# A change to a kernel

A Trainium2 kernel in raw Bass. Each change is traced through the code before it is run; then its result is given, and at the end why.

## The inputs

From the reference program:

~~~python
kernel_name = 'mk_decoder_postln_d1_seqx_r4_9f4146'
~~~

The reference program's inputs, by name, type and shape:

~~~text
x: float32 [8, 512, 256]
ctx_1024: float32 [8, 512, 256]
fside_BxSxS2_0: float32 [8, 512, 512]
L0_attn_wq: float32 [256, 256]
L0_attn_bq: float32 [256]
L0_attn_wk: float32 [256, 256]
L0_attn_bk: float32 [256]
L0_attn_wv: float32 [256, 256]
L0_attn_bv: float32 [256]
L0_attn_wo: float32 [256, 256]
L0_attn_bo: float32 [256]
L0_attn_gamma: float32 [256]
L0_attn_beta: float32 [256]
L0_xattn_Wq: float32 [256, 256]
L0_xattn_bq: float32 [256]
L0_xattn_Wk: float32 [256, 256]
L0_xattn_bk: float32 [256]
L0_xattn_Wv: float32 [256, 256]
L0_xattn_bv: float32 [256]
L0_xattn_beta_risk: float32 []
L0_xattn_beta_prio: float32 []
L0_xattn_beta_impl: float32 []
L0_ffn_router_w: float32 [8, 256]
L0_ffn_w1: float32 [8, 1024, 256]
L0_ffn_b1: float32 [8, 1024]
L0_ffn_w2: float32 [8, 256, 1024]
L0_ffn_b2: float32 [8, 256]
~~~

## The kernel

This version passes the check below. Parts that the changes do not touch are left out, as marked.

~~~python
from contextlib import ExitStack
import concourse.bass as bass
from concourse import mybir
F32 = mybir.dt.float32
BF16 = mybir.dt.bfloat16
FP16 = mybir.dt.float16
I32 = mybir.dt.int32
U32 = mybir.dt.uint32
ALU = mybir.AluOpType
ACT = mybir.ActivationFunctionType
AX = mybir.AxisListType
P = 128
E = 256
ET = E // P
HEADS = 4
HT = 32
G = 16
D = 16
S = 512
NJ = S // P
B = 8
T = B * S
UNITS = T // P
QB = S // P
TERMS = 6
KROWS = TERMS * D
VW = 50
NE = 8
FF = 1024
FC = FF // P
REGION = T + P
XW = E + 2
TILES = (2 * T + NE * (P - 1)) // P + 1
TILES += -TILES % 4
DUMP = 2 * T
EPS = 1e-5
class Count:
    def __init__(self, base, mul, add):
        self.base, self.mul, self.add = base, mul, add
    def __add__(self, k):
        return Count(self.base, self.mul, self.add + k)
    def __sub__(self, k):
        return self + -k
    def __mul__(self, k):
        return Count(self.base, self.mul * k, self.add * k)
    __rmul__ = __mul__
def at(count):
    if not isinstance(count, Count):
        return count
    return count.add if isinstance(count.base, int) else count.base * count.mul + count.add
class Unit:
    def __init__(self, base, off, total=UNITS):
        self.base, self.off, self.total = base, off, total
        self.r = off % 4
        self.n = Count(base, 4, off)
        self.b = Count(base, 1, off // 4)
    def plus(self, k):
        return Unit(self.base, self.off + k, self.total)
    def fixed(self):
        return isinstance(self.base, int)
    def real(self):
        return not self.fixed() or 0 <= self.off < self.total
    def among_first(self, k):
        return self.fixed() and self.off < k
    def first(self):
        return self.among_first(1)
def build_decoder(nc, a, out):
    ctx = ExitStack()
    with ctx:
        def sb(name, shape, dt):
            return ctx.enter_context(nc.sbuf_tensor("b_" + name, shape, dt))
        def ps(name, shape, dt):
            return ctx.enter_context(nc.psum_tensor("p_" + name, shape, dt))
        def sem(name):
            return ctx.enter_context(nc.semaphore("s_" + name))
        sorted_x = nc.dram_tensor("sorted_x", (NE * REGION + P, XW), F32).ap()
        results = nc.dram_tensor("results", (2 * T + P, E), F32).ap()
        x2_dram = nc.dram_tensor("x2_dram", (UNITS, P, E), F32).ap()
        identf = sb("identf", [P, P], F32)
        identb = sb("identb", [P, P], BF16)
        before = sb("before", [P, P], BF16)
        onesb = sb("onesb", [P, P], BF16)
        iota8 = sb("iota8", [P, NE], F32)
        ids = sb("ids", [P, 2], F32)
        half = sb("half", [P, 1], F32)
# ... lines 86 to 94 left out
        arena2 = sb("arena2", [P, NE * FC * E], F32)
        arena1 = sb("arena1", [P, NE * ET * FF], F32)
        arenaf = sb("arenaf", [P, 2 * ET * FF], F32)
        carved = {"b_arena2": 0, "b_arena1": 0, "b_arenaf": 0}
        def carve(words, arena=arena2):
            carved[arena.name] += words
            return arena[:, carved[arena.name] - words:carved[arena.name]]
        def square(t):
            return t.rearrange("p (e n) -> p e n", e=ET)
# ... lines 104 to 107 left out
        w2 = arena2[:, :].rearrange("p (e c n) -> p e c n", e=NE, c=FC)
        wqkv = square(carve(ET * 3 * E, arena1))
        bqkv = carve(3 * E, arena1)
        q32 = carve(3 * E, arena1)
        xq = carve(G * TERMS * D // 2, arena1).bitcast(BF16).rearrange("p (g a d) -> p g a d", g=G, a=TERMS)
        xk = carve(G * TERMS * D // 2, arena1).bitcast(BF16).rearrange("p (g a d) -> p g a d", g=G, a=TERMS)
        xv = carve(G * VW // 2, arena1).bitcast(BF16).rearrange("p (g w) -> p g w", g=G)
        xt = carve(4 * E, arena1).rearrange("p (u e t) -> p u e t", u=4, e=ET)
        ct = carve(4 * E, arena1).rearrange("p (u e t) -> p u e t", u=4, e=ET)
        ks = [carve(HEADS * S // 2, arena1).bitcast(BF16) for _ in range(4)]
        vs = carve(4 * HEADS * NJ * VW // 2, arena1).bitcast(BF16).rearrange("p (u h w) -> p u h w", u=4, h=HEADS)
        wo = square(carve(ET * E, arenaf))
        wqx = square(carve(ET * E, arenaf))
        wkx = square(carve(ET * E, arenaf))
        wvx = square(carve(ET * E, arenaf))
        phs = carve(S, arenaf)
# ... lines 124 to 126 left out
        xin = sb("xin", [P, 4, E], F32)
        phi = sb("phi", [P, 4, S], F32)
# ... lines 129 to 151 left out
        pl = sb("pl", [P, 2, 2, XW], F32)
# ... lines 153 to 160 left out
        base = sb("base", [P, NE], F32)
# ... lines 162 to 165 left out
        w1 = arena1
        b1 = sb("b1", [P, NE * FC], F32)
        b2 = phi[:, :, :].rearrange("p u s -> p (u s)")
        pad = sb("pad", [P, XW], F32)
# ... lines 170 to 180 left out
        xg = sb("xg", [P, 4, XW], F32)
        w1f = arenaf[:, :].rearrange("p (a f) -> p a f", a=2)
        xgt = x1t, x2t
        hidden = [kx[:, 0:FC * P], kx[:, FC * P:2 * FC * P]]
        bw = sb("bw", [P, E], F32)
        yo = vx[:, 0:2 * E].rearrange("p (a e) -> p a e", a=2)
        res = phi[:, :, :]
        x2in = xin
        tot = arena2[:, 0:4 * E].rearrange("p (u e) -> p u e", u=4)
        fst = sb("fst", [P, 4, 6], F32)
        fmv = sb("fmv", [P, 4, 2], F32)
        fve = sb("fve", [P, 4], F32)
        frs = sb("frs", [P, 4], F32)
        fout = arena2[:, 4 * E:8 * E].rearrange("p (u e) -> p u e", u=4)
        pm = ps("pm", [P, 2, S], F32)
        pe_ = ps("pe", [P, 2, S], F32)
        pv = ps("pv", [P, 2, S], F32)
        pz = ps("pz", [P, 2, S], F32)
        def zb(bank):
            return pz[:, bank, :].bitcast(BF16)
        VEND = 2 * NJ * VW
# ... lines 202 to 206 left out
        s_k = sem("constants_made")
# ... lines 208 to 218 left out
        s_tr = sem("stack_transposed")
        s_stk = sem("stack_written")
        s_vs = [sem(f"values_moved{g}") for g in range(4)]
        s_mxq = sem("max_scores")
# ... lines 223 to 227 left out
        s_qkt = sem("exp_scores")
        s_exp = sem("exp_written")
        s_lo = sem("low_written")
        s_pv = sem("values_summed")
# ... lines 232 to 248 left out
        s_vt = sem("vx_done")
# ... lines 250 to 261 left out
        s_x2d = [sem(f"x2_stored{g}") for g in range(2)]
# ... lines 263 to 270 left out
        s_w1 = sem("w1_loaded")
        s_w2 = sem("w2_loaded")
        s_b = sem("expert_biases_loaded")
        s_pad = sem("pad_steps")
        s_padd = sem("pads_written")
# ... lines 276 to 281 left out
        s_fh = sem("hidden_banks")
        s_fg = sem("gelu_banks")
        s_fy = sem("expert_out")
        s_fb = sem("bias_weighted")
        s_fo = sem("result_written")
        s_fs = sem("results_scattered")
        s_rl = [sem(f"results_loaded{g}") for g in range(4)]
        s_ra = sem("results_added")
        s_ln = sem("last_ln_steps")
        s_lr = sem("last_rstd")
        s_ly = sem("output_written")
        s_lo_ = [sem(f"output_stored{g}") for g in range(4)]
        block = ctx.enter_context(nc.Block())
        loads = [
            (wqkv[:], a["wqkv"]), (wo[:], a["wo"]), (wqx[:], a["wqx"]), (wkx[:], a["wkx"]), (wvx[:], a["wvx"]),
            (rw[:], a["rw"]), (bqkv[:], a["bqkv"].partition_broadcast(P)), (bo[:], a["bo"].partition_broadcast(P)),
            (gamma[:], a["gamma"].partition_broadcast(P)), (beta[:], a["beta"].partition_broadcast(P)),
            (bvx[:], a["bvx"].partition_broadcast(P)), (bqx[:], a["bqx"]), (bkx[:], a["bkx"]),
# ... lines 300 to 303 left out
        NLOADS = 16 * len(loads)
        NCONST = 16
        STACKS = [8, 11, 12, 13]
        LEADS = dict(front=3, peak=2, row=1, soft=0, attn=-1, cross=-2, route=-3)
        def stages(i):
            return {name: Unit(i.base[name] if i.looped else 0, i.off + lead) for name, lead in LEADS.items()}
        class Iteration:
            def __init__(self, base, off):
                self.base, self.off, self.looped = base, off, base is not None
        def own(eng, b, most=6):
            copy = eng.alloc_register(f"stage_base{nc.next_id()}")
            eng.reg_mov(copy, b)
            return eng.snap(copy, min_val=1, max_val=most)
        def run(eng, iteration):
            for n in range(-3, 4):
                iteration(stages(Iteration(None, n)), False)
            with eng.Fori(1, 7) as b:
                base = {name: own(eng, b) for name in LEADS}
                for r in range(4):
                    iteration(stages(Iteration(base, r)), r == 0)
            for n in range(28, 35):
                iteration(stages(Iteration(None, n)), n == 28)
        def run_tiles(eng, iteration):
            for n in range(-1, 4):
                iteration(Unit(0, n, TILES))
            with eng.Fori(1, TILES // 4 - 1) as b:
                base = own(eng, b, TILES // 4 - 2)
                for r in range(4):
                    iteration(Unit(base, r, TILES))
            for n in range(TILES - 4, TILES + 1):
                iteration(Unit(0, n, TILES))
        def run_last(eng, iteration):
            for n in range(4):
                iteration(Unit(0, n))
            with eng.Fori(1, UNITS // 4) as b:
                base = own(eng, b, UNITS // 4 - 1)
                for r in range(4):
                    iteration(Unit(base, r))
            iteration(Unit(0, UNITS))
        @block.sync
        def _(sp):
            with nc.allow_non_contiguous_dma(reason="bias columns"):
                for dst, src in loads:
                    sp.dma_start(dst, src).then_inc(s_w, 16)
            def load_t(u):
                if not u.real():
                    return
                if not (u.among_first(4)):
                    sp.wait_ge(s_vt, at(u.n - 3))
                sp.dma_start(xt[:, u.r], a["xt"][bass.ds(at(u.n), 1)].rearrange("o p e t -> p (o e) t")).then_inc(s_xt[u.r], 16)
                sp.dma_start(ct[:, u.r], a["ct"][bass.ds(at(u.n), 1)].rearrange("o p e t -> p (o e) t")).then_inc(s_xt[u.r], 16)
            def iteration(st_, _):
                load_t(st_["front"].plus(1))
                i = st_["soft"]
                if i.real():
                    if not (i.among_first(4)):
                        sp.wait_ge(s_ph, at(i.n - 3))
                    sp.dma_start(xin[:, i.r], a["x"][bass.ds(at(i.n), 1)].rearrange("o t e -> (o t) e")).then_inc(s_xp[i.r], 16)
                    sp.dma_start(phi[:, i.r], a["phi"][bass.ds(at(i.n), 1)].rearrange("o t e -> (o t) e")).then_inc(s_xp[i.r], 16)
                u = st_["route"]
                if u.real():
                    sp.wait_ge(s_x2, at(u.n + 1))
                    sp.dma_start(x2_dram[bass.ds(at(u.n), 1)].rearrange("o t e -> (o t) e"), pl[:, u.r % 2, 0, 0:E]).then_inc(s_x2d[u.r % 2], 16)
                u = st_["row"]
                if u.real():
                    sp.wait_ge(s_mrow, at(u.n + 1))
                    for t in range(3):
                        sp.dma_start(qs[u.r][KROWS + t:KROWS + t + 1, :].rearrange("o (m q) -> o m q", q=P),
                                     mrow[16 * t:16 * t + 16, :]).then_inc(s_mr[u.r], 16)
                u = st_["front"]
                if u.real():
                    sp.wait_ge(s_xv, at(u.n + 1))
                    sp.nop(nofuse=True)
                    if not (u.among_first(4)):
                        sp.wait_ge(s_pv, at(4 * u.n - 12))
                    for hh in range(HEADS):
                        for g4 in range(4):
                            sp.dma_start(vs[HT * g4:HT * g4 + HT, u.r, hh, :],
                                         xv[HT * hh:HT * hh + HT, 4 * g4:4 * g4 + 4, :].rearrange("p g w -> p (g w)")).then_inc(s_vs[u.r], 16)
            load_t(Unit(0, 0))
            run(sp, iteration)
            sp.wait_ge(s_pv, 4 * UNITS)
            for e in range(NE):
                sp.dma_start(w1[:, e * ET * FF:(e + 1) * ET * FF].rearrange("p (k f) -> p k f", k=ET), a["w1"][e]).then_inc(s_w1, 16)
            sp.dma_start(b1[:].rearrange("p (e c) -> p e c", e=NE), a["b1"]).then_inc(s_b, 16)
            sp.wait_ge(s_ph, UNITS)
            sp.dma_start(b2[:], a["b2"].partition_broadcast(P)).then_inc(s_b, 16)
            for e in range(NE):
                sp.dma_start(w2[:, e], a["w2"][e].rearrange("c p n -> p c n")).then_inc(s_w2, 16)
            def fetch(t):
                if not t.real():
                    return
                if not t.among_first(4):
                    sp.wait_ge(s_fs, at(16 * t.n - 48))
                row = sp.value_load(table[0:1, 0, bass.ds(at(t.n), 1)], min_val=0, max_val=NE * REGION)
                sp.dma_start(xg[:, t.r, :], sorted_x[bass.ds(row, P), :]).then_inc(s_fx[t.r], 16)
            sp.wait_ge(s_tab, 1)
            for g in range(2):
                sp.wait_ge(s_sc[g], 32 * UNITS // 2)
            sp.wait_ge(s_padd, 16 * (NE + 1))
            fetch(Unit(0, 0, TILES))
            run_tiles(sp, lambda t: fetch(t.plus(2)))
            def last(u):
                if u.real():
                    if not u.among_first(4):
                        sp.wait_ge(s_ln, at(4 * u.n - 15))
                    sp.dma_start(res[:, u.r], results[0:2 * T].rearrange("(u t c) e -> u t (c e)", t=P, c=2)[bass.ds(at(u.n), 1)]
                                 .rearrange("o t e -> (o t) e")).then_inc(s_rl[u.r], 16)
                    sp.dma_start(x2in[:, u.r], x2_dram[bass.ds(at(u.n), 1)].rearrange("o t e -> (o t) e")).then_inc(s_rl[u.r], 16)
            sp.wait_ge(s_fs, 16 * TILES)
            for g in range(2):
                sp.wait_ge(s_x2d[g], 16 * UNITS // 2)
            run_last(sp, last)
        @block.gpsimd
        def _(pool):
            for t, v in ((identf, 0.0), (identb, 0.0), (before, 1.0), (onesb, 1.0), (half, -0.5)):
                pool.memset(t[:], v).then_inc(s_k, 1)
            pool.memset(xv[:, :, 3 * D:3 * D + 1], 1.0).then_inc(s_k, 1)
            pool.memset(xv[:, :, 3 * D + 1:VW], 0.0).then_inc(s_k, 1)
            pool.memset(pad[:], 0.0).then_inc(s_k, 1)
            pool.iota(starts[:], [[REGION, NE]], base=0, channel_multiplier=0, allow_small_or_imprecise_dtypes=True)
            pool.iota(iotap[:], [[DUMP, 2]], base=0, channel_multiplier=1, allow_small_or_imprecise_dtypes=True)
            pool.iota(tiles[:], [[1, TILES]], base=0, channel_multiplier=0, allow_small_or_imprecise_dtypes=True)
            pool.iota(iota8[:], [[1, NE]], base=0, channel_multiplier=0, allow_small_or_imprecise_dtypes=True)
            pool.iota(cnt[:], [[REGION, NE]], base=0, channel_multiplier=0, allow_small_or_imprecise_dtypes=True)
            pool.iota(ids[:], [[1, 2]], base=0, channel_multiplier=2, allow_small_or_imprecise_dtypes=True).then_inc(s_k, 1)
            pool.wait_ge(s_k, NCONST - 3)
            for t in (identf, identb):
                pool.affine_select(out=t[:], in_=t[:], compare_op=ALU.not_equal, fill=1.0, base=0,
                                   pattern=[[-1, P]], channel_multiplier=1).then_inc(s_k, 1)
            pool.affine_select(out=before[:], in_=before[:], compare_op=ALU.is_ge, fill=0.0, base=-1,
                               pattern=[[1, P]], channel_multiplier=-1).then_inc(s_k, 1)
            pool.wait_ge(s_w, NLOADS)
            pool.wait_ge(s_k, NCONST)
            def rstd(which, ready, count, done):
                pool.wait_ge(ready, at(count))
                pool.tensor_tensor(rs[:, which:which + 1], ve[:, which:which + 1], half[:], ALU.pow).then_inc(done, 1)
            def iteration(st_, _):
                soft, attn, route = st_["soft"], st_["attn"], st_["route"]
                if route.real():
                    rstd(2, s_l5, 5 * route.n + 5, s_rs5)
                for k in range(16):
                    if k == 11 and attn.real():
                        rstd(0, s_l1, 4 * attn.n + 4, s_rs1)
                    if k == 14 and attn.real():
                        rstd(1, s_l2, 6 * attn.n + 6, s_rs2)
                    if soft.real():
                        hh, j = divmod(k, NJ)
                        c0 = (hh * NJ + j) * S
                        pool.wait_ge(s_exp, at(16 * soft.n + k + 1))
                        pool.tensor_tensor(low[:, c0:c0 + S], prob[:, c0:c0 + S], prob_hi[:, 2 * c0 + 1:2 * c0 + 2 * S:2],
                                           ALU.subtract).then_inc(s_lo, 1)
                    if k == 4 and attn.real():
                        pool.wait_ge(s_xp[attn.r], at(32 * attn.b + 32))
                        if not attn.first():
                            pool.wait_ge(s_x1, at(attn.n))
                        pool.tensor_tensor(xb[:, 0, :], xin[:, attn.r, :], bo[:], ALU.add).then_inc(s_xb, 1)
                        pool.tensor_tensor(xb[:, 1, :], xin[:, attn.r, :], beta[:], ALU.add).then_inc(s_xb, 1)
                    if k == 13 and route.real():
                        pool.wait_ge(s_rd, at(7 * route.n + 7))
                        pool.wait_ge(s_pl2, at(route.n + 1))
                        g = route.r % 2
                        pool.nop(nofuse=True)
                        for c in range(2):
                            pool.indirect_dma_start(sorted_x, bass.IndirectOffsetOnAxis(ap=slot[:, g, c:c + 1], axis=0),
                                                    pl[:, g, c, :], None, bounds_check=NE * REGION + P - 1).then_inc(s_sc[g], 16)
            run(pool, iteration)
            pool.wait_ge(s_pad, 3)
            for e in range(NE):
                pool.indirect_dma_start(sorted_x, bass.IndirectOffsetOnAxis(ap=padto[:, e:e + 1], axis=0),
                                        pad[:], None, bounds_check=NE * REGION + P - 1).then_inc(s_padd, 16)
            pool.dma_start(sorted_x[NE * REGION:NE * REGION + P, :], pad[:]).then_inc(s_padd, 16)
            def scatter(t):
                t = t.plus(-1)
                if t.real():
                    pool.wait_ge(s_fo, at(t.n + 1))
                    if not t.first():
                        pool.wait_ge(s_fs, at(16 * t.n))
                    pool.nop(nofuse=True)
                    pool.indirect_dma_start(results, bass.IndirectOffsetOnAxis(ap=xg[:, t.r, E + 1:E + 2].bitcast(U32), axis=0),
                                            yo[:, t.r % 2, :], None, bounds_check=2 * T + P - 1).then_inc(s_fs, 16)
            run_tiles(pool, scatter)
            def last(u):
                if u.real():
                    pool.wait_ge(s_rl[u.r], at(32 * u.b + 32))
                    pool.tensor_tensor(tot[:, u.r, :], res[:, u.r, 0:E], res[:, u.r, E:2 * E], ALU.add).then_inc(s_ra, 1)
                u = u.plus(-1)
                if u.real():
                    pool.wait_ge(s_ln, at(4 * u.n + 4))
                    pool.tensor_tensor(frs[:, u.r:u.r + 1], fve[:, u.r:u.r + 1], half[:], ALU.pow).then_inc(s_lr, 1)
            run_last(pool, last)
        @block.tensor
        def _(pe):
            pe.wait_ge(s_w, NLOADS)
            pe.wait_ge(s_k, NCONST)
            read = {}
            def bank(z, reader, count):
                if z in read:
                    pe.wait_ge(read[z][0], at(read[z][1]))
                read[z] = (reader, count)
# ... lines 504 to 607 left out
            def iteration(st_, entry):
                peak, soft = st_["peak"], st_["soft"]
                if entry:
                    read[0] = (s_l5, 5 * st_["cross"].plus(-1).n + 2)
                    read[1] = (s_vte, st_["peak"].plus(-1).n + 1)
                for k in range(16):
                    hh, j = divmod(k, NJ)
                    q0 = hh * S
                    if peak.real():
                        if k == 0:
                            pe.wait_ge(s_stk, at(4 * peak.n + 4))
                        if not (peak.first() and k < 2):
                            pe.wait_ge(s_red, at(16 * peak.n + k - 1))
                        nc.tensor.matmul(pm[:, k % 2, :], qs[peak.r][0:KROWS, q0 + j * P:q0 + j * P + P],
                                         ks[peak.r][0:KROWS, q0:q0 + S], start=True, stop=True).then_inc(s_mxq, 1)
                    if soft.real():
                        if k == 0:
                            pe.wait_ge(s_mr[soft.r], at(48 * soft.b + 48))
                        if not (soft.first() and k < 2):
                            pe.wait_ge(s_exp, at(16 * soft.n + k - 1))
                        nc.tensor.matmul(pe_[:, k % 2, :], ks[soft.r][0:KROWS + 3, q0 + j * P:q0 + j * P + P],
                                         qs[soft.r][0:KROWS + 3, q0:q0 + S], start=True, stop=True).then_inc(s_qkt, 1)
                    u = soft if k >= 6 else st_["attn"]
                    if u.real():
                        hv, c = divmod((k - 6) % 16, NJ)
                        if c == 0:
                            pe.wait_ge(s_lo, at(16 * u.n + 4 * hv + 4))
                            if hv == 0:
                                pe.wait_ge(s_vs[u.r], at(256 * u.b + 256))
                            if hv % 2 == 0 and not u.first():
                                pe.wait_ge(s_vsum, at(2 * u.n + hv // 2 - 1))
                            if hv == 0 and st_["row"].real():
                                pe.wait_ge(s_mrow, at(st_["row"].n + 1))
                            if hv == 2 and st_["route"].real():
                                pe.wait_ge(s_rd, at(7 * st_["route"].n + 5))
                        dst = pv[:, hv // 2, (hv % 2) * NJ * VW + c * VW:(hv % 2) * NJ * VW + c * VW + 3 * D + 1]
                        for jj in range(NJ):
                            p0 = (hv * NJ + jj) * S + c * P
                            v = vs[:, u.r, hv, jj * VW:jj * VW + 3 * D + 1]
                            nc.tensor.matmul(dst, prob_hi[:, 2 * p0 + 1:2 * p0 + 2 * P:2], v, start=jj == 0, stop=False)
                            last = nc.tensor.matmul(dst, low[:, p0:p0 + P], v, start=False, stop=jj == NJ - 1)
                        if c == NJ - 1:
                            last.then_inc(s_pv, 1)
                    side(k, st_)
# ... lines 652 to 690 left out
        def _(act):
# ... lines 692 to 694 left out
            def stack_evac(n, front, z):
                dst = (qs if n < 2 else ks)[front.r]
                h = n % 2
                act.wait_ge(s_tr, at(4 * front.n + n + 1))
                o = dst[0:KROWS, :].rearrange("p (h g s) -> p g h s", h=HEADS, g=G)[:, 8 * h:8 * h + 8]
                act.activation(o, zb(z)[0:KROWS, :].rearrange("p (g h s) -> p g h s", g=8, h=HEADS), ACT.Copy).then_inc(s_stk, 1)
            def side(k, st_):
# ... lines 702 to 775 left out
                if k == 11 and cross.real():
# ... lines 777 to 779 left out
                    act.activation(p5t[:], pz[:, 0, :].rearrange("p (j t) -> p j t", j=QB), ACT.Copy).then_inc(s_pte, 1)
            def iteration(st_, _):
                soft = st_["soft"]
                for k in range(16):
                    if soft.real():
                        hh, j = divmod(k, NJ)
                        c0 = (hh * NJ + j) * S
                        if j == 0 and not soft.first():
                            act.wait_ge(s_pv, at(4 * soft.n - 3 + hh))
                        act.wait_ge(s_qkt, at(16 * soft.n + k + 1))
                        act.activation(prob[:, c0:c0 + S], pe_[:, k % 2, :], ACT.Exp, scale=0.25).then_inc(s_exp, 1)
                    side(k, st_)
            run(act, iteration)
            act.wait_ge(s_tab, 1)
            act.wait_ge(s_b, 32)
            def tile(t):
                if not t.real():
# ... lines 797 to 802 left out
                        act.wait_ge(s_fh, at(2 * t.n + 1 + c // 4))
                    last = act.activation(hidden[t.r % 2][:, c * P:c * P + P], (pm, pe_)[t.r % 2][:, c // 4, (c % 4) * P:(c % 4) * P + P],
                                          ACT.Gelu, bias=b1[:, bass.ds(expert * FC + c, 1)])
                    if c % 4 == 3:
                        last.then_inc(s_fg, 1)
            run_tiles(act, tile)
            def last(u):
                u = u.plus(-1)
                if u.real():
                    act.wait_ge(s_ly, at(u.n + 1))
                    act.dma_start(out[bass.ds(at(u.n), 1)].rearrange("o t e -> (o t) e"), fout[:, u.r]).then_inc(s_lo_[u.r], 16)
            run_last(act, last)
            for g in range(4):
                act.wait_ge(s_lo_[g], 16 * UNITS // 4)
        @block.vector
        def _(dve):
            for g in range(4):
                dve.memset(ks[g][KROWS:KROWS + 3, :], 1.0).then_inc(s_k, 1)
            dve.wait_ge(s_w, NLOADS)
            dve.wait_ge(s_k, NCONST)
            dve.tensor_tensor(coef[:, 0:1], betas[:, 0:1], betas[:, 1:2], ALU.add).then_inc(s_c2, 1)
            dve.wait_ge(s_c2, 1)
            dve.tensor_scalar(coef[:, 1:2], coef[:, 0:1], betas[:, 2:3], 16.0, ALU.subtract, ALU.mult).then_inc(s_c2, 1)
            def groups(t):
                return t.rearrange("p (g d) -> p g d", g=G)
            def stats(src, w, s, n0):
                dve.wait_ge(s, at(n0))
                dve.bn_stats(st[:, w, :], src).then_inc(s, 1)
                dve.wait_ge(s, at(n0 + 1))
                dve.nop(nofuse=True)
                dve.bn_aggr(mv[:, w, :], st[:, w, :]).then_inc(s, 1)
                dve.wait_ge(s, at(n0 + 2))
                dve.tensor_scalar(ve[:, w:w + 1], mv[:, w, 1:2], EPS, None, ALU.add).then_inc(s, 1)
            def average(q, u):
                dve.wait_ge(s_pv, at(4 * u.n + 2 * q + 2))
                v = pv[:, q, 0:8 * VW].rearrange("p (a w) -> p a w", w=VW)
                dve.tensor_reduce(psums[:], v[:, :, 0:3 * D].rearrange("p a (t d) -> p a d t", t=3), AX.X, ALU.add)
                dve.reciprocal(prec[:], v[:, :, 3 * D]).then_inc(s_vsum, 1)
                dve.wait_ge(s_vsum, at(2 * u.n + q + 1))
                if q == 0 and not u.first():
                    dve.wait_ge(s_ctr, at(u.n))
                dve.tensor_tensor(cx[:, q * P:q * P + P].rearrange("p (a d) -> p a d", d=D), psums[:],
                                  prec[:].unsqueeze(2).to_broadcast([P, 8, D]), ALU.mult).then_inc(s_c, 1)
            def side(k, st_):
                front, peak, row, soft, attn = st_["front"], st_["peak"], st_["row"], st_["soft"], st_["attn"]
# ... lines 848 to 910 left out
                if k == 8 and route.real():
# ... lines 912 to 922 left out
                    dve.tensor_copy(topf[:], topi[:, 0:2]).then_inc(s_rc, 1)
                    dve.wait_ge(s_rc, at(c0 + 5))
                    for c in range(2):
                        dve.tensor_scalar(oh[:, c, :], iota8[:], topf[:, c:c + 1], None, ALU.is_equal).then_inc(s_rc, 1)
                    dve.wait_ge(s_rc, at(c0 + 7))
                    dve.tensor_tensor(chosen[:], oh[:, 0, :], oh[:, 1, :], ALU.add).then_inc(s_rc, 1)
                if k == 9 and front.real():
# ... lines 930 to 937 left out
                if k == 12 and route.real():
                    g = route.r % 2
                    c0 = 7 * route.n
                    dve.wait_ge(s_e2, at(route.n + 1))
                    dve.tensor_scalar(gate[:, 2:3], gate[:, 1:2], 1.0, None, ALU.add).then_inc(s_rd, 1)
                    dve.wait_ge(s_pf, at(route.n + 1))
                    dve.tensor_tensor(base[:], prefix, cnt[:], ALU.add).then_inc(s_rd, 1)
                    dve.wait_ge(s_rd, at(c0 + 2))
                    dve.reciprocal(pl[:, g, 0, E:E + 1], gate[:, 2:3]).then_inc(s_rd, 1)
                    for c in range(2):
                        last = dve.tensor_tensor_reduce(out=ohb[:, c, :], in0=oh[:, c, :], in1=base[:], scale=1.0, scalar=0.0,
                                                        op0=ALU.mult, op1=ALU.add, accum_out=slotf[:, c:c + 1])
                    last.then_inc(s_rd, 1)
                    dve.tensor_tensor(cnt[:], cnt[:], totals, ALU.add).then_inc(s_rd, 1)
                    dve.wait_ge(s_rd, at(c0 + 5))
                    dve.tensor_copy(slot[:, g, :], slotf[:])
                    dve.tensor_tensor(pl[:, g, 1, E:E + 1], gate[:, 1:2], pl[:, g, 0, E:E + 1], ALU.mult).then_inc(s_rd, 1)
                    dve.tensor_copy(pl[:, g, :, E + 1].bitcast(I32), ids[:]).then_inc(s_rd, 1)
                    dve.tensor_scalar(ids[:], ids[:], 2.0 * P, None, ALU.add)
                if k == 13 and attn.real():
                    c0 = 6 * attn.n
                    dve.wait_ge(s_rs1, at(attn.n + 1))
                    dve.tensor_scalar(z1[:], y1[:], mv[:, 0, 0:1], rs[:, 0:1], ALU.subtract, ALU.mult).then_inc(s_l2, 1)
                    dve.wait_ge(s_l2, at(c0 + 1))
                    dve.tensor_tensor(z1[:], z1[:], gamma[:], ALU.mult).then_inc(s_l2, 1)
                    dve.wait_ge(s_l2, at(c0 + 2))
                    dve.tensor_tensor(z1[:], z1[:], xb[:, 1, :], ALU.add).then_inc(s_l2, 1)
                    stats(z1[:], 1, s_l2, c0 + 3)
# ... lines 966 to 970 left out
                if k == 15 and cross.real():
                    dve.wait_ge(s_l5, at(5 * cross.n + 1))
                    dve.wait_ge(s_pv5, at(cross.n + 1))
                    dve.scalar_tensor_tensor(out=y2[:], in0=pz[:, 0, 0:E], scalar=sum5[:, 1:2], in1=x1[:, cross.r % 2, :],
                                             op0=ALU.mult, op1=ALU.add).then_inc(s_l5, 1)
                    stats(y2[:], 2, s_l5, 5 * cross.n + 2)
            def iteration(st_, _):
                peak = st_["peak"]
                for k in range(16):
                    if peak.real():
                        dve.wait_ge(s_mxq, at(16 * peak.n + k + 1))
                        dve.tensor_reduce(nmx[:, peak.r % 2, k:k + 1], pm[:, k % 2, :], AX.X, ALU.max, negate=True).then_inc(s_red, 1)
                    side(k, st_)
            run(dve, iteration)
            dve.wait_ge(s_rd, 7 * UNITS)
            dve.tensor_copy(pad[:, E + 1:E + 2].bitcast(I32), iotap[:, 1:2]).then_inc(s_pad, 1)
            dve.tensor_scalar(padf[:], cnt[:], iotap[:, 0:1], None, ALU.add).then_inc(s_pad, 1)
            dve.wait_ge(s_pad, 2)
            dve.tensor_copy(padto[:], padf[:]).then_inc(s_pad, 1)
            def step(n):
                dve.wait_ge(s_plan, n)
# ... lines 992 to 1017 left out
            step(n0 + 5)
            dve.tensor_scalar(table[:, 0, :], tabf[:, 2, :], float(NE * REGION), None, ALU.min).then_inc(s_tab, 1)
            dve.wait_ge(s_tab, 1)
            dve.wait_ge(s_w1, 16 * NE)
            dve.wait_ge(s_b, 32)
            def prepare(n):
                if not n.real():
                    return
                expert = dve.value_load(table[0:1, 1, bass.ds(at(n.n), 1)], min_val=0, max_val=NE - 1)
                if not n.among_first(2):
                    dve.wait_ge(s_fh, at(2 * n.n - 2))
                dve.tensor_copy(w1f[:, n.r % 2, :], w1[:, bass.ds(expert * (ET * FF), ET * FF)]).then_inc(s_fw, 1)
                dve.wait_ge(s_ft, at(n.n + 1))
                dve.tensor_copy(xgt[n.r % 2][:], pz[:, n.r % 2, 0:E].rearrange("p (e t) -> p e t", e=ET)).then_inc(s_fxt, 1)
            def tile(t):
                prepare(t.plus(1))
                o = t.plus(-1)
                if o.real():
                    expert = dve.value_load(table[0:1, 1, bass.ds(at(o.n), 1)], min_val=0, max_val=NE - 1)
                    w = xg[:, o.r, E:E + 1]
                    if not o.first():
                        dve.wait_ge(s_fo, at(o.n))
                    dve.tensor_scalar(bw[:], b2[:, bass.ds(expert * E, E)], w, None, ALU.mult).then_inc(s_fb, 1)
                    dve.wait_ge(s_fb, at(o.n + 1))
                    dve.wait_ge(s_fy, at(o.n + 1))
                    if not o.among_first(2):
                        dve.wait_ge(s_fs, at(16 * o.n - 16))
                    dve.scalar_tensor_tensor(out=yo[:, o.r % 2, :], in0=pv[:, o.r % 2, 0:E], scalar=w, in1=bw[:],
                                             op0=ALU.mult, op1=ALU.add).then_inc(s_fo, 1)
            run_tiles(dve, tile)
            def last(u):
                if u.real():
                    c0 = 4 * u.n
                    dve.wait_ge(s_ra, at(u.n + 1))
                    dve.wait_ge(s_rl[u.r], at(32 * u.b + 32))
                    dve.tensor_tensor(tot[:, u.r, :], tot[:, u.r, :], x2in[:, u.r, :], ALU.add).then_inc(s_ln, 1)
                    dve.wait_ge(s_ln, at(c0 + 1))
                    dve.bn_stats(fst[:, u.r, :], tot[:, u.r, :]).then_inc(s_ln, 1)
                    dve.wait_ge(s_ln, at(c0 + 2))
                    dve.nop(nofuse=True)
                    dve.bn_aggr(fmv[:, u.r, :], fst[:, u.r, :]).then_inc(s_ln, 1)
                    dve.wait_ge(s_ln, at(c0 + 3))
                    dve.tensor_scalar(fve[:, u.r:u.r + 1], fmv[:, u.r, 1:2], EPS, None, ALU.add).then_inc(s_ln, 1)
                u = u.plus(-1)
                if u.real():
                    dve.wait_ge(s_lr, at(u.n + 1))
                    if not u.among_first(4):
                        dve.wait_ge(s_lo_[u.r], at(16 * u.b))
                    dve.tensor_scalar(fout[:, u.r, :], tot[:, u.r, :], fmv[:, u.r, 0:1], frs[:, u.r:u.r + 1],
                                      ALU.subtract, ALU.mult).then_inc(s_ly, 1)
            run_last(dve, last)
    return nc
def kernel(**inputs):
    import numpy as np
    import concourse.bacc as bacc
    from concourse.bass_utils import run_bass_kernel_spmd
    def units_transposed(x):
        return x.reshape(UNITS, P, ET, P).transpose(0, 3, 2, 1)
    def weight(w):
        return w.reshape(ET, P, -1).transpose(1, 0, 2)
    g = {k: np.asarray(v) for k, v in inputs.items()}
    arrays = {
        "x": g["x"].reshape(UNITS, P, E),
        "xt": units_transposed(g["x"]),
        "ct": units_transposed(g["ctx_1024"]),
        "phi": g["fside_BxSxS2_0"].reshape(UNITS, P, S),
        "wqkv": weight(np.concatenate([g["L0_attn_wq"], g["L0_attn_wk"], g["L0_attn_wv"]], 1)),
        "bqkv": np.concatenate([g["L0_attn_bq"], g["L0_attn_bk"], g["L0_attn_bv"]]),
        "wo": weight(g["L0_attn_wo"]),
        "bo": g["L0_attn_bo"],
        "gamma": g["L0_attn_gamma"],
        "beta": g["L0_attn_beta"],
        "wqx": weight(g["L0_xattn_Wq"].T),
        "wkx": weight(g["L0_xattn_Wk"].T),
        "wvx": weight(g["L0_xattn_Wv"].T),
        "bqx": g["L0_xattn_bq"].reshape(ET, P).T,
        "bkx": g["L0_xattn_bk"].reshape(ET, P).T,
        "bvx": g["L0_xattn_bv"],
        "beta_risk": g["L0_xattn_beta_risk"].reshape(1),
        "beta_prio": g["L0_xattn_beta_prio"].reshape(1),
        "beta_impl": g["L0_xattn_beta_impl"].reshape(1),
        "rw": weight(g["L0_ffn_router_w"].T),
        "w1": g["L0_ffn_w1"].transpose(0, 2, 1).reshape(NE, ET, P, FF).transpose(0, 2, 1, 3),
        "b1": g["L0_ffn_b1"].reshape(NE, FC, P).transpose(2, 0, 1),
        "w2": g["L0_ffn_w2"].transpose(0, 2, 1).reshape(NE, FC, P, E),
        "b2": g["L0_ffn_b2"].reshape(NE * E),
    }
    nc = bacc.Bacc("TRN2", target_bir_lowering=False, num_devices=1)
    tensors, sent = {}, {}
    for name, x in arrays.items():
        sent[f"in_{name}"] = np.ascontiguousarray(x)
        tensors[name] = nc.dram_tensor(f"in_{name}", x.shape, mybir.dt.from_np(x.dtype), kind="ExternalInput").ap()
    out = nc.dram_tensor("out_x", (UNITS, P, E), F32, kind="ExternalOutput").ap()
    build_decoder(nc, tensors, out)
    got = run_bass_kernel_spmd(nc, [sent], core_ids=[0])
    return got.results[0]["out_x"].reshape(B, S, E)
~~~

## The check

Each version is built for the chip and then run in the instruction-level simulator with its race detector on. The run must end, and the outputs must be finite and agree with the reference within bounds. A version can fail by a data race, a semaphore race, a deadlock, NaN or inf, wrong values, a read of memory that it has not written, or a refusal by the build. The simulator fills memory that was never written with NaN and refuses most reads of bytes that still belong to an earlier tile.

## Change 1, to the kernel above

~~~diff
--- before.py
+++ after.py
@@ -30,9 +30,10 @@
 FC = FF // P
 REGION = T + P
 XW = E + 2
-TILES = (2 * T + NE * (P - 1)) // P + 1
-TILES += -TILES % 4
-DUMP = 2 * T
+TILES = (2 * T + NE * (P - 1)) // P
+DUMP = T
+LAST = 4
+GROUPS = UNITS // LAST
 EPS = 1e-5
 class Count:
     def __init__(self, base, mul, add):
@@ -74,8 +75,7 @@
         def sem(name):
             return ctx.enter_context(nc.semaphore("s_" + name))
         sorted_x = nc.dram_tensor("sorted_x", (NE * REGION + P, XW), F32).ap()
-        results = nc.dram_tensor("results", (2 * T + P, E), F32).ap()
-        x2_dram = nc.dram_tensor("x2_dram", (UNITS, P, E), F32).ap()
+        sums = nc.dram_tensor("sums", (T + P, E), F32).ap()
         identf = sb("identf", [P, P], F32)
         identb = sb("identb", [P, P], BF16)
         before = sb("before", [P, P], BF16)
@@ -114,6 +114,7 @@
         xv = carve(G * VW // 2, arena1).bitcast(BF16).rearrange("p (g w) -> p g w", g=G)
         xt = carve(4 * E, arena1).rearrange("p (u e t) -> p u e t", u=4, e=ET)
         ct = carve(4 * E, arena1).rearrange("p (u e t) -> p u e t", u=4, e=ET)
+        carve(4 * ET * FF - carved["b_arena1"], arena1)
         ks = [carve(HEADS * S // 2, arena1).bitcast(BF16) for _ in range(4)]
         vs = carve(4 * HEADS * NJ * VW // 2, arena1).bitcast(BF16).rearrange("p (u h w) -> p u h w", u=4, h=HEADS)
         wo = square(carve(ET * E, arenaf))
@@ -184,14 +185,13 @@
         hidden = [kx[:, 0:FC * P], kx[:, FC * P:2 * FC * P]]
         bw = sb("bw", [P, E], F32)
         yo = vx[:, 0:2 * E].rearrange("p (a e) -> p a e", a=2)
-        res = phi[:, :, :]
-        x2in = xin
-        tot = arena2[:, 0:4 * E].rearrange("p (u e) -> p u e", u=4)
-        fst = sb("fst", [P, 4, 6], F32)
-        fmv = sb("fmv", [P, 4, 2], F32)
-        fve = sb("fve", [P, 4], F32)
-        frs = sb("frs", [P, 4], F32)
-        fout = arena2[:, 4 * E:8 * E].rearrange("p (u e) -> p u e", u=4)
+        tot = arena1[:, 0:UNITS * E].rearrange("p (u e) -> p u e", e=E)
+        fout = arena1[:, UNITS * E:2 * UNITS * E].rearrange("p (u e) -> p u e", e=E)
+        fst = sb("fst", [P, 2, LAST, 6], F32)
+        fmv = sb("fmv", [P, 2, LAST, 2], F32)
+        fve = sb("fve", [P, 2, LAST], F32)
+        frs = sb("frs", [P, 2, LAST], F32)
+        fnb = sb("fnb", [P, 2, LAST], F32)
         pm = ps("pm", [P, 2, S], F32)
         pe_ = ps("pe", [P, 2, S], F32)
         pv = ps("pv", [P, 2, S], F32)
@@ -285,12 +285,12 @@
         s_fb = sem("bias_weighted")
         s_fo = sem("result_written")
         s_fs = sem("results_scattered")
-        s_rl = [sem(f"results_loaded{g}") for g in range(4)]
-        s_ra = sem("results_added")
+        s_rl = [sem(f"sums_loaded{g}") for g in range(GROUPS)]
         s_ln = sem("last_ln_steps")
+        s_nb = sem("last_bias")
         s_lr = sem("last_rstd")
         s_ly = sem("output_written")
-        s_lo_ = [sem(f"output_stored{g}") for g in range(4)]
+        s_out = sem("output_stored")
         block = ctx.enter_context(nc.Block())
         loads = [
             (wqkv[:], a["wqkv"]), (wo[:], a["wo"]), (wqx[:], a["wqx"]), (wkx[:], a["wkx"]), (wvx[:], a["wvx"]),
@@ -326,20 +326,12 @@
         def run_tiles(eng, iteration):
             for n in range(-1, 4):
                 iteration(Unit(0, n, TILES))
-            with eng.Fori(1, TILES // 4 - 1) as b:
-                base = own(eng, b, TILES // 4 - 2)
+            with eng.Fori(1, (TILES - 2) // 4) as b:
+                base = own(eng, b, (TILES - 2) // 4 - 1)
                 for r in range(4):
                     iteration(Unit(base, r, TILES))
-            for n in range(TILES - 4, TILES + 1):
+            for n in range(4 * ((TILES - 2) // 4), TILES + 1):
                 iteration(Unit(0, n, TILES))
-        def run_last(eng, iteration):
-            for n in range(4):
-                iteration(Unit(0, n))
-            with eng.Fori(1, UNITS // 4) as b:
-                base = own(eng, b, UNITS // 4 - 1)
-                for r in range(4):
-                    iteration(Unit(base, r))
-            iteration(Unit(0, UNITS))
         @block.sync
         def _(sp):
             with nc.allow_non_contiguous_dma(reason="bias columns"):
@@ -363,7 +355,7 @@
                 u = st_["route"]
                 if u.real():
                     sp.wait_ge(s_x2, at(u.n + 1))
-                    sp.dma_start(x2_dram[bass.ds(at(u.n), 1)].rearrange("o t e -> (o t) e"), pl[:, u.r % 2, 0, 0:E]).then_inc(s_x2d[u.r % 2], 16)
+                    sp.dma_start(sums[bass.ds(at(u.n) * P, P), :], pl[:, u.r % 2, 0, 0:E]).then_inc(s_x2d[u.r % 2], 16)
                 u = st_["row"]
                 if u.real():
                     sp.wait_ge(s_mrow, at(u.n + 1))
@@ -380,16 +372,41 @@
                         for g4 in range(4):
                             sp.dma_start(vs[HT * g4:HT * g4 + HT, u.r, hh, :],
                                          xv[HT * hh:HT * hh + HT, 4 * g4:4 * g4 + 4, :].rearrange("p g w -> p (g w)")).then_inc(s_vs[u.r], 16)
+            def load_w1(*experts):
+                for e in experts:
+                    sp.dma_start(w1[:, e * ET * FF:(e + 1) * ET * FF].rearrange("p (k f) -> p k f", k=ET), a["w1"][e]).then_inc(s_w1, 16)
+            def load_w2(*experts):
+                for e in experts:
+                    sp.dma_start(w2[:, e], a["w2"][e].rearrange("c p n -> p c n")).then_inc(s_w2, 16)
+            def with_weights(st_, entry):
+                iteration(st_, entry)
+                soft = st_["soft"]
+                if not soft.fixed():
+                    return
+                if soft.off == UNITS - 3:
+                    sp.wait_ge(s_vt, UNITS)
+                    sp.wait_ge(s_tr, 4 * UNITS)
+                    for g in range(4):
+                        sp.wait_ge(s_vs[g], 256 * UNITS // 4)
+                    load_w1(0, 1, 2, 3)
+                if soft.off == UNITS - 2:
+                    sp.wait_ge(s_mxq, 16 * UNITS)
+                    sp.wait_ge(s_qkt, 16 * (UNITS - 2))
+                    load_w1(4)
+                    load_w2(6)
+                if soft.off == UNITS - 1:
+                    sp.wait_ge(s_pv, 4 * UNITS - 2)
+                    load_w2(0, 1, 4)
+                if soft.off == UNITS:
+                    sp.wait_ge(s_pv, 4 * UNITS)
+                    load_w1(5, 6)
+                    load_w2(2, 3, 5, 7)
+            load_w1(7)
+            sp.dma_start(b1[:].rearrange("p (e c) -> p e c", e=NE), a["b1"]).then_inc(s_b, 16)
             load_t(Unit(0, 0))
-            run(sp, iteration)
-            sp.wait_ge(s_pv, 4 * UNITS)
-            for e in range(NE):
-                sp.dma_start(w1[:, e * ET * FF:(e + 1) * ET * FF].rearrange("p (k f) -> p k f", k=ET), a["w1"][e]).then_inc(s_w1, 16)
-            sp.dma_start(b1[:].rearrange("p (e c) -> p e c", e=NE), a["b1"]).then_inc(s_b, 16)
+            run(sp, with_weights)
             sp.wait_ge(s_ph, UNITS)
             sp.dma_start(b2[:], a["b2"].partition_broadcast(P)).then_inc(s_b, 16)
-            for e in range(NE):
-                sp.dma_start(w2[:, e], a["w2"][e].rearrange("c p n -> p c n")).then_inc(s_w2, 16)
             def fetch(t):
                 if not t.real():
                     return
@@ -400,20 +417,16 @@
             sp.wait_ge(s_tab, 1)
             for g in range(2):
                 sp.wait_ge(s_sc[g], 32 * UNITS // 2)
-            sp.wait_ge(s_padd, 16 * (NE + 1))
+            sp.wait_ge(s_padd, 16 * (NE + 2))
             fetch(Unit(0, 0, TILES))
             run_tiles(sp, lambda t: fetch(t.plus(2)))
-            def last(u):
-                if u.real():
-                    if not u.among_first(4):
-                        sp.wait_ge(s_ln, at(4 * u.n - 15))
-                    sp.dma_start(res[:, u.r], results[0:2 * T].rearrange("(u t c) e -> u t (c e)", t=P, c=2)[bass.ds(at(u.n), 1)]
-                                 .rearrange("o t e -> (o t) e")).then_inc(s_rl[u.r], 16)
-                    sp.dma_start(x2in[:, u.r], x2_dram[bass.ds(at(u.n), 1)].rearrange("o t e -> (o t) e")).then_inc(s_rl[u.r], 16)
             sp.wait_ge(s_fs, 16 * TILES)
-            for g in range(2):
-                sp.wait_ge(s_x2d[g], 16 * UNITS // 2)
-            run_last(sp, last)
+            for g in range(GROUPS):
+                sp.dma_start(tot[:, g * LAST:(g + 1) * LAST, :], sums[g * LAST * P:(g + 1) * LAST * P, :].rearrange("(u t) e -> t u e", t=P)).then_inc(s_rl[g], 16)
+            for g in range(GROUPS):
+                sp.wait_ge(s_ly, 2 * g + 2)
+                sp.dma_start(out[g * LAST:(g + 1) * LAST].rearrange("u t e -> t u e"), fout[:, g * LAST:(g + 1) * LAST, :]).then_inc(s_out, 16)
+            sp.wait_ge(s_out, 16 * GROUPS)
         @block.gpsimd
         def _(pool):
             for t, v in ((identf, 0.0), (identb, 0.0), (before, 1.0), (onesb, 1.0), (half, -0.5)):
@@ -426,7 +439,7 @@
             pool.iota(tiles[:], [[1, TILES]], base=0, channel_multiplier=0, allow_small_or_imprecise_dtypes=True)
             pool.iota(iota8[:], [[1, NE]], base=0, channel_multiplier=0, allow_small_or_imprecise_dtypes=True)
             pool.iota(cnt[:], [[REGION, NE]], base=0, channel_multiplier=0, allow_small_or_imprecise_dtypes=True)
-            pool.iota(ids[:], [[1, 2]], base=0, channel_multiplier=2, allow_small_or_imprecise_dtypes=True).then_inc(s_k, 1)
+            pool.iota(ids[:], [[0, 2]], base=0, channel_multiplier=1, allow_small_or_imprecise_dtypes=True).then_inc(s_k, 1)
             pool.wait_ge(s_k, NCONST - 3)
             for t in (identf, identb):
                 pool.affine_select(out=t[:], in_=t[:], compare_op=ALU.not_equal, fill=1.0, base=0,
@@ -473,6 +486,10 @@
                 pool.indirect_dma_start(sorted_x, bass.IndirectOffsetOnAxis(ap=padto[:, e:e + 1], axis=0),
                                         pad[:], None, bounds_check=NE * REGION + P - 1).then_inc(s_padd, 16)
             pool.dma_start(sorted_x[NE * REGION:NE * REGION + P, :], pad[:]).then_inc(s_padd, 16)
+            pool.dma_start(sums[DUMP:DUMP + P, :], pad[:, 0:E]).then_inc(s_padd, 16)
+            pool.wait_ge(s_padd, 16 * (NE + 2))
+            for g in range(2):
+                pool.wait_ge(s_x2d[g], 16 * UNITS // 2)
             def scatter(t):
                 t = t.plus(-1)
                 if t.real():
@@ -480,18 +497,12 @@
                     if not t.first():
                         pool.wait_ge(s_fs, at(16 * t.n))
                     pool.nop(nofuse=True)
-                    pool.indirect_dma_start(results, bass.IndirectOffsetOnAxis(ap=xg[:, t.r, E + 1:E + 2].bitcast(U32), axis=0),
-                                            yo[:, t.r % 2, :], None, bounds_check=2 * T + P - 1).then_inc(s_fs, 16)
+                    pool.indirect_dma_start(sums, bass.IndirectOffsetOnAxis(ap=xg[:, t.r, E + 1:E + 2].bitcast(U32), axis=0),
+                                            yo[:, t.r % 2, :], None, bounds_check=T + P - 1, compute_op=ALU.add).then_inc(s_fs, 16)
             run_tiles(pool, scatter)
-            def last(u):
-                if u.real():
-                    pool.wait_ge(s_rl[u.r], at(32 * u.b + 32))
-                    pool.tensor_tensor(tot[:, u.r, :], res[:, u.r, 0:E], res[:, u.r, E:2 * E], ALU.add).then_inc(s_ra, 1)
-                u = u.plus(-1)
-                if u.real():
-                    pool.wait_ge(s_ln, at(4 * u.n + 4))
-                    pool.tensor_tensor(frs[:, u.r:u.r + 1], fve[:, u.r:u.r + 1], half[:], ALU.pow).then_inc(s_lr, 1)
-            run_last(pool, last)
+            for g in range(GROUPS):
+                pool.wait_ge(s_ln, 3 * g + 3)
+                pool.tensor_tensor(frs[:, g % 2, :], fve[:, g % 2, :], half[:].to_broadcast([P, LAST]), ALU.pow).then_inc(s_lr, 1)
         @block.tensor
         def _(pe):
             pe.wait_ge(s_w, NLOADS)
@@ -806,14 +817,12 @@
                     if c % 4 == 3:
                         last.then_inc(s_fg, 1)
             run_tiles(act, tile)
-            def last(u):
-                u = u.plus(-1)
-                if u.real():
-                    act.wait_ge(s_ly, at(u.n + 1))
-                    act.dma_start(out[bass.ds(at(u.n), 1)].rearrange("o t e -> (o t) e"), fout[:, u.r]).then_inc(s_lo_[u.r], 16)
-            run_last(act, last)
-            for g in range(4):
-                act.wait_ge(s_lo_[g], 16 * UNITS // 4)
+            for g in range(GROUPS):
+                act.wait_ge(s_nb, g + 1)
+                for u in range(LAST // 2, LAST):
+                    last = act.activation(fout[:, g * LAST + u, :], tot[:, g * LAST + u, :], ACT.Identity,
+                                          bias=fnb[:, g % 2, u:u + 1], scale=frs[:, g % 2, u:u + 1])
+                last.then_inc(s_ly, 1)
         @block.vector
         def _(dve):
             for g in range(4):
@@ -953,7 +962,7 @@
                     dve.tensor_copy(slot[:, g, :], slotf[:])
                     dve.tensor_tensor(pl[:, g, 1, E:E + 1], gate[:, 1:2], pl[:, g, 0, E:E + 1], ALU.mult).then_inc(s_rd, 1)
                     dve.tensor_copy(pl[:, g, :, E + 1].bitcast(I32), ids[:]).then_inc(s_rd, 1)
-                    dve.tensor_scalar(ids[:], ids[:], 2.0 * P, None, ALU.add)
+                    dve.tensor_scalar(ids[:], ids[:], float(P), None, ALU.add)
                 if k == 13 and attn.real():
                     c0 = 6 * attn.n
                     dve.wait_ge(s_rs1, at(attn.n + 1))
@@ -1045,27 +1054,30 @@
                     dve.scalar_tensor_tensor(out=yo[:, o.r % 2, :], in0=pv[:, o.r % 2, 0:E], scalar=w, in1=bw[:],
                                              op0=ALU.mult, op1=ALU.add).then_inc(s_fo, 1)
             run_tiles(dve, tile)
-            def last(u):
-                if u.real():
-                    c0 = 4 * u.n
-                    dve.wait_ge(s_ra, at(u.n + 1))
-                    dve.wait_ge(s_rl[u.r], at(32 * u.b + 32))
-                    dve.tensor_tensor(tot[:, u.r, :], tot[:, u.r, :], x2in[:, u.r, :], ALU.add).then_inc(s_ln, 1)
-                    dve.wait_ge(s_ln, at(c0 + 1))
-                    dve.bn_stats(fst[:, u.r, :], tot[:, u.r, :]).then_inc(s_ln, 1)
-                    dve.wait_ge(s_ln, at(c0 + 2))
-                    dve.nop(nofuse=True)
-                    dve.bn_aggr(fmv[:, u.r, :], fst[:, u.r, :]).then_inc(s_ln, 1)
-                    dve.wait_ge(s_ln, at(c0 + 3))
-                    dve.tensor_scalar(fve[:, u.r:u.r + 1], fmv[:, u.r, 1:2], EPS, None, ALU.add).then_inc(s_ln, 1)
-                u = u.plus(-1)
-                if u.real():
-                    dve.wait_ge(s_lr, at(u.n + 1))
-                    if not u.among_first(4):
-                        dve.wait_ge(s_lo_[u.r], at(16 * u.b))
-                    dve.tensor_scalar(fout[:, u.r, :], tot[:, u.r, :], fmv[:, u.r, 0:1], frs[:, u.r:u.r + 1],
-                                      ALU.subtract, ALU.mult).then_inc(s_ly, 1)
-            run_last(dve, last)
+            for g in range(GROUPS + 1):
+                if g < GROUPS:
+                    i = g % 2
+                    dve.wait_ge(s_rl[g], 16)
+                    if g >= 2:
+                        dve.wait_ge(s_ly, 2 * g - 2)
+                    for u in range(LAST):
+                        last = dve.bn_stats(fst[:, i, u, :], tot[:, g * LAST + u, :])
+                    last.then_inc(s_ln, 1)
+                    dve.wait_ge(s_ln, 3 * g + 1)
+                    for u in range(LAST):
+                        last = dve.bn_aggr(fmv[:, i, u, :], fst[:, i, u, :])
+                    last.then_inc(s_ln, 1)
+                    dve.wait_ge(s_ln, 3 * g + 2)
+                    dve.tensor_scalar(fve[:, i, :], fmv[:, i, :, 1], EPS, None, ALU.add).then_inc(s_ln, 1)
+                if g > 0:
+                    g, i = g - 1, (g - 1) % 2
+                    dve.wait_ge(s_lr, g + 1)
+                    dve.scalar_tensor_tensor(out=fnb[:, i, :], in0=fmv[:, i, :, 0], scalar=-1.0, in1=frs[:, i, :],
+                                             op0=ALU.mult, op1=ALU.mult).then_inc(s_nb, 1)
+                    for u in range(LAST // 2):
+                        last = dve.tensor_scalar(fout[:, g * LAST + u, :], tot[:, g * LAST + u, :], fmv[:, i, u, 0:1], frs[:, i, u:u + 1],
+                                                 ALU.subtract, ALU.mult)
+                    last.then_inc(s_ly, 1)
     return nc
 def kernel(**inputs):
     import numpy as np
~~~

### Trace

**1. The hunks in order.**
- Constants: `TILES` formula, `DUMP = T`, `LAST`, `GROUPS`.
- DRAM: `sums` replaces `results` and `x2_dram`.
- Arena1: a filler `carve` before `ks`. `tot` and `fout` move to arena1, with small `fst/fmv/fve/frs/fnb` in two slots.
- Semaphores: `s_rl` becomes 8; `s_nb` and `s_out` are new; `s_ra` and `s_lo_` go.
- `run_tiles` bounds change and `run_last` goes.
- SP: x2 goes to `sums`, weight loads move into `with_weights`, and the final loads and stores are unrolled.
- Pool: `ids` pattern, zeroing of dump rows, accumulating scatter, `frs` by group.
- ACT: half of the output. DVE: `ids` step, grouped layer norm, the other half.

**2. Tile counts.** 8192 + 8·127 = 9208, and 9208 // 128 = 71. The sum of eight rounded-up counts cannot exceed 71. Prologue is -1..3; the loop bound is 69 // 4 = 17, so b = 1..16 covers 4..67; the tail is 68..71. `own` gets 16, which matches. `fetch(t.plus(2))` gives 1..5, 6..69, then 70, with 0 fetched beforehand. Every tile appears once.

**3. Arena1 map, in words.** `wqkv` 1536, `bqkv` 2304, `q32` 3072, `xq` 3840, `xk` 4608, `xv` 5008, `xt` 6032, `ct` 7056. The filler is 1136 and ends at 8192. `ks` covers 8192..12288 and `vs` ends at 13888. An expert takes 2048: experts 0-3 lie over the front buffers, 4 over `ks[0:2]`, 5 over `ks[2:4]`, 6 over `vs`, 7 over free words from 14336. So the early `load_w1(7)` touches none of these buffers.

**4. Does an early w1 load overwrite live data?** After iteration 29, SP waits `s_vt` 32, `s_tr` 128 and every `s_vs[g]` at 2048, which is 8 units × 256. These cover `xt/ct`, the transposes of `xq/xk`, and the DMAs out of `xv`. After iteration 30 it waits `s_mxq` 512 and `s_qkt` 480: all peak matmuls are done, and soft units 28 and 29 have finished with `ks[0]` and `ks[1]`. Experts 5 and 6 follow `s_pv` 128. The waits fit the map.

**5. The w2 loads.** The carves of arena2 are left out, so the layout is not settled here. `s_pv` 126 means heads 0 and 1 of unit 31 are summed, and 128 means all. The PE's wait on `s_w2` is left out too.

**6. Can SP's waits block the others?** Before its wait at iteration 29, SP has issued row 30, soft 29 and route 26. PE in iteration 29 needs `s_mr` of unit 29 and `s_stk` of unit 31, from earlier trips. `entry` shows `s_vte` following `peak`, which is 31 there. `s_pv` 126 falls in PE iteration 31 and 128 in 32. No printed cycle appears.

**7. Are accumulated rows correct and ordered?** `ids` is p, p and steps by 128, so both choices carry the token number. A tile holds one expert's tokens, hence distinct rows, and pad rows carry 4096 + p. The Trainium skill's DMA page requires unique indices within one DMA and a wait between accumulates on the same bytes. `pool.wait_ge(s_fs, at(16 * t.n))` supplies the second. x2 rows are complete by `s_x2d` 256 each, and dump rows by `s_padd` 160, both before the first scatter. Accumulate issued from GpSimd is legal.

**8. Final loads.** SP waits `s_fs` 16·71 before it fills `tot` (words 0..8192). Every w1 copy precedes its tile's matmul, result and scatter, so arena1 is free. `fout` ends at 16384, exactly the arena. Source and destination are both [128, 4, 256].

**9. Group norm, data side.** `bn_stats`, `bn_aggr` and `fve` are separated by `s_ln` 3g+1 and 3g+2; Pool waits 3g+3. The `nop` before `bn_aggr` is removed, but the wait remains. DVE waits `s_lr` g+1 before `fnb`, and ACT waits `s_nb` g+1, which carries `frs`, `fmv` and `tot` by the chain. The value is x·rstd − mean·rstd, as needed. Slot reuse at group g is guarded by `dve.wait_ge(s_ly, 2 * g - 2)`.

**10. Does `s_ly` name both writers?** DVE and ACT each add 1 per group, and SP waits `2 * g + 2` before storing group g. Could one engine supply both counts?
- Group 0: DVE adds 1 in trip 1. Trip 2 waits 2, and DVE has given only 1, so ACT's group 0 must be done before DVE writes group 1. SP's wait for 2 is sound.
- Middle, trip 5: the wait is 8. DVE has given 4, and ACT can have given at most 4 since `s_nb` is 4. Both halves of group 3 are therefore done before DVE's output for group 4. Sound.
- Trip 7: the wait is 12, giving 6 and 6. DVE then issues `s_nb` 7 and outputs group 6, so DVE stands at 7.
- Trip 8: `if g < GROUPS` is false, so the guard, which would be 14, is absent. DVE waits only `s_lr` 8. Pool gives that from `s_ln` 24, which DVE reached in trip 7. ACT is nowhere in this chain. DVE outputs group 7 and stands at 8.

**11. Following that to SP.** For g = 6, SP waits `s_ly` 14. It can be met by 7 + 7, or by DVE 8 + ACT 6. In the second case ACT's group 6 activations into `fout[:, 26]` and `fout[:, 27]` may still be running while SP stores `fout[:, 24:28]`. The engines are independent and synchronize only through semaphores, per the Trainium skill's architecture overview. Nothing else orders ACT group 6 with DVE group 7's increment. The last wait, 16, needs all increments and is sound.

**12. Could the opposite excess occur?** ACT's group 7 needs `s_nb` 8, which DVE issues in trip 8 after its in-order group 6 outputs. ACT running ahead is not needed for the fault. DVE's final increment alone suffices.

**13. Weighing.** The early weights, the accumulating scatter and the tile count hold as far as printed. The final-trip increment of `s_ly` is unordered with SP's wait for 14: different increments can satisfy that wait. The store of an unfinished half is its consequence and depends on timing, whereas the ambiguous wait is present on every schedule. The forecast is a semaphore race on `s_ly`, with a data race on `fout` as the less likely report.

Verdict before the run: it fails with a semaphore race (chance of passing: 14 in 100).

### Result

The version failed with a semaphore race.

~~~text
SemaphoreRace: SP (I-854) waits for semaphore $210 s_output_written >= 14, which can be met by DVE (I-12453) (incremented it to 13), Activation (I-9465) (incremented it to 14) and also by DVE (I-12453) (incremented it to 13), DVE (I-12457) (incremented it to 15): on hardware the wait may pass after either.
~~~

## Trying a fix

Steps 10 and 11 found this. SP's wait for `s_output_written >= 14` counts DVE's I-12453 and Activation's I-9465, yet DVE's I-12457, the group 7 increment, can replace the latter. The repair must order I-12457 after both.

~~~diff
--- before.py
+++ after.py
@@ -1056,9 +1056,9 @@
             run_tiles(dve, tile)
             for g in range(GROUPS + 1):
+                if g >= 2:
+                    dve.wait_ge(s_ly, 2 * g - 2)
                 if g < GROUPS:
                     i = g % 2
                     dve.wait_ge(s_rl[g], 16)
-                    if g >= 2:
-                        dve.wait_ge(s_ly, 2 * g - 2)
                     for u in range(LAST):
                         last = dve.bn_stats(fst[:, i, u, :], tot[:, g * LAST + u, :])
~~~

Trip 8 now waits for 14. DVE has given 7 by then, and ACT at most 7 because `s_nb` is 7, so both halves of group 6 precede DVE's last increment. ACT's group 6 needs only `s_nb` 7 from trip 7, so no cycle forms. ACT's group 7 follows trip 8's `s_nb`. Earlier trips keep their guard. The remaining risk is a hidden fault in the early weight loads over left-out buffers. Chance of passing: 87 in 100.

The patched version passed the check.

The run confirms that the guard in trip 8 removes the race and that no second fault shows in the check; the patched version was not run on a chip. The patch cures the fault, since DVE's last increment now follows both increments of group 6. That order was not the only repair, as "must" above has it: ordering I-12457 after SP's wait, or giving each engine a semaphore of its own for SP to wait on, would also have removed the race. It gives up one overlap: DVE's `fnb` and output for group 7 no longer run beside Activation's half of group 6. Every part of the change stays.

## Why change 1 failed

The deciding rule is how a wait for at least a count is judged. An increment that it did not count, and that can stand in for one it counted, is safe only if ordered after the wait or after the increments it counted; DVE's last one was ordered after neither.

Engines synchronize only through semaphores, per the Trainium skill's architecture overview, so a chip could have stored stale data (not run). Before the change, only DVE incremented `s_ly`, so its own order protected the wait.

The trace in hindsight. The forecast was right. Step 10 decided it by running the guard to trip 8, where it is absent, and step 11 carried that to the wait for 14; both hold. Step 5 rested on left-out arena2 carves and the PE wait on `s_w2`; steps 4 and 6 rested partly on left-out code, such as `side`, where most reads of the front buffers and the increments of `s_vt` and `s_tr` stand. The patched version keeps the early weight loads, the 71 tiles and the accumulating scatter, so those doubts close for the simulator only.

To carry over. When a change splits one result between two engines that increment one semaphore, run the consumer's waits through the last trips, where a guard inside an `if g < GROUPS` drops out, and check whether one engine's extra increment can stand in for the other's.
